# A change to a kernel

A Trainium2 kernel in raw Bass. Each change is traced through the code before it is run; then its result is given, and at the end why.

## The inputs

From the reference program:

~~~python
kernel_name = 'mk_flamingo_gated_d1_seqx_r4_fad4f6'
~~~

The reference program's inputs, by name, type and shape:

~~~text
x: float32 [8, 512, 256]
ctx_1024: float32 [8, 512, 256]
g_xattn: float32 [1]
g_ffn: float32 [1]
L0_ffn_wq: float32 [256, 256]
L0_ffn_wk: float32 [256, 256]
L0_ffn_wv: float32 [256, 256]
L0_ffn_wo: float32 [256, 256]
L0_ffn_w_router: float32 [256, 8]
L0_ffn_wg: float32 [8, 256, 704]
L0_ffn_wu: float32 [8, 256, 704]
L0_ffn_wd: float32 [8, 704, 256]
L0_ffn_g1: float32 [256]
L0_ffn_g2: float32 [256]
~~~

## The kernel

This version passes the check below. Parts that the changes do not touch are left out, as marked.

~~~python
from contextlib import ExitStack
import math
import numpy as np
import concourse.bass as bass
from concourse import mybir
ALU = mybir.AluOpType
ACT = mybir.ActivationFunctionType
AX = mybir.AxisListType
F32, BF16, F32R = mybir.dt.float32, mybir.dt.bfloat16, mybir.dt.float32r
I32, U32 = mybir.dt.int32, mybir.dt.uint32
P = 128
B, S, D = 8, 512, 256
H, DH = 16, 16
E, F = 8, 704
QT = S // P
DC = D // P
HG = 4
MAX_RING = 3
G = H // HG
KROWS = 6 * DH
STACK_LOADS = 6
NEGROWS = 3
DX = D + 2
T = B * S
NT = T // P
CAP = T + P
TILES = 2 * T // P + E - 1
SPARE = TILES - 2 * T // P
ROWS = E * CAP + SPARE * P
CHUNKS = ((0, 512), (512, 1024), (1024, 2 * F))
UP_RING = 4
SEEN = CHUNKS[1][1] - F
FC = (F + P - 1) // P
FP = FC * P
TAIL = F - (FC - 1) * P
OWNERS = 4
ROW_RING = 4
WG, WD = DC * F, FC * D
WALL = 2 * WG + WD
SCALE = float(DH) ** -0.5
MASKED = -3.0e38
LAST = B - 1
VALUES_AT = 1
UNITS = [("cross", 0), ("cross", 1)] + [unit for b in range(B - 2) for unit in (("cross", b + 2), ("own", b))] + [("own", B - 2), ("own", B - 1)]
UNIT_OF = {unit: u for u, unit in enumerate(UNITS)}
class Step:
    def __init__(self, i):
        self.i = i
    def half(self, n):
        u = 2 * (self.i + 1) + n
        return (*UNITS[u], u) if 0 <= u < len(UNITS) else None
    def wait(self, eng, sem, v):
        if v > 0:
            eng.wait_ge(sem, v)
    def max_of(self, s):
        u = self.half(s // 4)
        return u and (*u, s % 4)
    def main_of(self, s):
        n, g = [(-1, 2), (-1, 3), (0, 0), (0, 1), (0, 2), (0, 3), (1, 0), (1, 1)][s]
        u = self.half(n)
        return u and (*u, g)
    def tail_of(self, s):
        return self.main_of(s - 1) if s else Step(self.i - 1).main_of(7)
    def neg_of(self, s):
        return self.max_of(s - 1) if s else Step(self.i - 1).max_of(7)
STEPS = range(-1, B)
def is_self(which):
    return which != "cross"
def value_tile(which, b):
    return "own" if (which, b) == ("cross", 1) or is_self(which) and b != LAST - 1 else "cross"
def max_slots():
    slots, done = [], 0
    for which, _ in UNITS:
        for many in G * ((4, 2, 2) + (1,) * 8 if which == "own" else (1,) * 16):
            slots.append((done, many))
            done += many
    return slots
MAX_SLOTS = max_slots()
MAX_SLOT_OF = {first + n: (k, n, many) for k, (first, many) in enumerate(MAX_SLOTS) for n in range(many)}
def run_steps(eng, body):
    for i in STEPS:
        body(Step(i))
def at(i, *units):
    return tuple(128 * i + u for u in units)
def stage(i, s):
    return 8 * i + s
BATCHES = range(B)
REGULAR_OWN = range(1, LAST - 1)
X_STATS = {b: at(b - 4, 68) if b > 2 else at(-1, 36) for b in range(2, B)}
X_TURNS = {1: at(-1, 2, 6), 2: at(-1, 50, 54), 3: at(0, 44, 48), **{b: at(b - 3, 4, 8) for b in range(4, B)}}
C_TURNS = {1: at(-1, 26, 30), 2: at(-1, 66, 70), 3: at(0, 52, 56), **{b: at(b - 3, 26, 30) for b in range(4, B)}}
X1_SUMS = {b: at(b - 2, 118, 128) for b in BATCHES} | {0: at(-1, 112, 114), 1: at(0, 46, 48), LAST: at(LAST - 2, 112, 114)}
X1_ENDS = {b: at(b - 1, 4) for b in BATCHES} | {0: at(-1, 116), 1: at(0, 50), LAST: at(LAST - 2, 116)}
HN1_ROWS = {b: at(b - 1, 20) for b in BATCHES} | {0: at(0, 0), 1: at(0, 60), LAST: at(LAST - 1, 0)}
HN1_TURNS = {b: at(b - 1, 72, 76) for b in REGULAR_OWN} | {0: at(0, 4, 8), LAST - 1: at(LAST - 2, 44, 48), LAST: at(LAST - 1, 4, 8)}
Q_HALVES = {b: at(b - 1, 80, 85) for b in REGULAR_OWN} | {0: at(0, 12, 17), LAST - 1: at(LAST - 2, 52, 57), LAST: at(LAST - 1, 12, 17)}
K_HALVES = {b: at(b - 1, 105, 117) for b in REGULAR_OWN} | {0: at(0, 22, 27), LAST - 1: at(LAST - 2, 82, 87), LAST: at(LAST - 1, 22, 27)}
V_HALVES = {b: at(b, 33, 38) for b in BATCHES} | {LAST - 1: at(LAST - 2, 118, 123), LAST: at(LAST - 1, 33, 38)}
ATT_TURNS = {b: at(b + 1, 52, 56) for b in BATCHES} | {LAST - 3: at(LAST - 2, 62, 66), LAST - 1: at(LAST - 1, 114, 118), LAST: at(LAST, 48, 52)}
WO_HALVES = {b: at(b + 1, 60, 66) for b in BATCHES} | {LAST - 3: at(LAST - 2, 70, 75), LAST - 1: at(LAST - 1, 122, 128), LAST: at(LAST, 56, 61)}
H_SUMS = {b: at(b + 1, 63, 69) for b in BATCHES} | {LAST - 3: at(LAST - 2, 73, 78), LAST - 1: at(LAST - 1, 125, 131), LAST: at(LAST, 59, 64)}
H_SQUARES = {b: at(b + 1, 71) for b in BATCHES} | {LAST - 3: at(LAST - 2, 80), LAST - 1: at(LAST, 5), LAST: at(LAST, 66)}
HN2_TURNS = {b: at(b + 1, 90, 94) for b in BATCHES} | {LAST - 3: at(LAST - 2, 94, 98), LAST - 1: at(LAST, 18, 22), LAST: at(LAST, 78, 82)}
LOGITS = {b: at(b + 1, 98) for b in BATCHES} | {LAST - 3: at(LAST - 2, 102), LAST - 1: at(LAST, 27), LAST: at(LAST, 87)}
CHOICES = {b: at(b + 1, 100, 102, 104) for b in BATCHES} | {LAST - 3: at(LAST - 2, 104, 106, 108), LAST - 1: at(LAST, 29, 31, 33),
                                                          LAST: at(LAST, 89, 91, 93)}
RANKS = {b: at(b + 1, 110) for b in BATCHES} | {LAST - 2: at(LAST - 1, 107), LAST - 1: at(LAST, 36), LAST: at(LAST, 96)}
PLACES = {b: at(b + 1, 113, 115, 122) for b in BATCHES} | {LAST - 2: at(LAST - 1, 109, 110, 112), LAST - 1: at(LAST, 39, 40, 41),
                                                         LAST: at(LAST, 98, 99, 100)}
XQ_STAGE = {b: stage(b - 4, 4) if b > 2 else stage(-1, 2) for b in range(2, B)}
X_STAGE = {1: stage(-1, 0), 2: stage(-1, 4), **{b: stage(b - 3, 2 + (b == 3)) for b in range(3, B)}}
C_STAGE = {1: stage(-1, 2), 2: stage(-1, 5), **{b: stage(b - 3, 3 + (b == 3)) for b in range(3, B)}}
V_STAGE = {1: stage(-1, 1), **{b: stage(b - 3, 5) for b in range(2, B)}}
XN_STAGE = {b: stage(b - 1, 0) for b in BATCHES} | {0: stage(-1, 7), 1: stage(0, 3), LAST: stage(LAST - 2, 7)}
ROTATE_STAGES = {b: (stage(b, 0), stage(b, 1), stage(b, 1), stage(b, 2)) for b in REGULAR_OWN} | \
# ... lines 116 to 118 left out
BASE_STAGE = {b: stage(b + 1, 5) for b in BATCHES} | {LAST - 1: stage(LAST, 1), LAST: stage(LAST + 1, 0)}
SCATTER_STAGES = {b: (stage(b + 2, 5), stage(b + 2, 6)) for b in BATCHES} | \
    {LAST - 4: (stage(LAST - 2, 2), stage(LAST - 2, 3)), LAST - 3: (stage(LAST - 1, 2), stage(LAST - 1, 4)),
     LAST - 2: (stage(LAST - 1, 7), stage(LAST, 0)), LAST - 1: (stage(LAST, 3),) * 2, LAST: (stage(LAST, 7),) * 2}
PIECES_IN_STEP = {-1: (0, 0, 1, 1, 1, 1, 1, 1), 0: (2, 0, 0, 0, 1, 2, 2, 2), LAST - 2: (0, 0, 2, 2, 0, 0, 2, 1),
                  LAST - 1: (2, 0, 0, 2, 1, 2, 2, 1), LAST: (0,) * 8}
def pieces_in(st):
    count = lambda n: PIECES_IN_STEP.get(n // 8, (0, 0, 0, 2, 3, 2, 1, 0))[n % 8]
    done = sum(count(n) for n in range(stage(-1, 0), st))
    return range(done, done + count(st))
def times(table, width=1):
    return {u + w: (b, c, w) for b, row in table.items() for c, u in enumerate(row) for w in range(width)}
def due(table, unit):
    rows = ((b, row if isinstance(row, tuple) else (row,)) for b, row in sorted(table.items()))
    return [(b, c) for b, row in rows for c, st in enumerate(row) if st == unit]
def aux_turns():
    named = (("x", X_TURNS), ("c", C_TURNS), ("hn1", HN1_TURNS), ("q", Q_HALVES), ("k", K_HALVES), ("v", V_HALVES),
             ("att", ATT_TURNS), ("wo", WO_HALVES), ("hn2", HN2_TURNS), ("lg", LOGITS), ("rank", RANKS))
    begun = sorted((u, (name, b, c)) for name, table in named for b, row in table.items() for c, u in enumerate(row))
    assert len({u for u, _ in begun}) == len(begun)
    return {use: n for n, (_, use) in enumerate(begun)}
AUX_TURN = aux_turns()
def parts_order(ahead, name):
    o = (0, 2)["qk".index(name)]
    fills = [(ahead[b], "x" if name == "q" else "c", b) for b in ahead] + [(ROTATE_STAGES[b][o], "oq" if name == "q" else "ok", b) for b in BATCHES]
    return [(kind, b) for _, kind, b in sorted(fills)]
PARTS_ORDER = {"q": parts_order({0: stage(-2, 0), **X_STAGE}, "q"), "k": parts_order({0: stage(-2, 0), **C_STAGE}, "k")}
def parts_made(name, b, c, n):
    by_halves = name[0] == "o" or b == 0
    return b * 6 + 3 * c + n + 1 if by_halves else b * 6 + 2 * (n + 1)
def reads_before(step, s, kind):
    of = Step.tail_of if kind == "tail" else Step.neg_of
    cur, s = step, s - 1
    while True:
        while s >= 0:
            u = of(cur, s)
            if u:
                return u[2] * G + u[3] + 1
            s -= 1
        if cur.i <= -2:
            return 0
        cur, s = Step(cur.i - 1), 7
def host_constants():
    p = np.arange(P)
    upper = np.where(p[None, :] > p[:, None], MASKED, 0.0)
    squares = np.stack([
        np.eye(P),
        upper,
        upper.T,
        (p[:, None] < p[None, :]) * 1.0,
        np.ones((P, P)),
    ], 1).astype(np.float32)
    inv_freq = 1.0 / 10000.0 ** (np.arange(0, DH, 2, dtype=np.float32) / DH)
    freqs = np.einsum("i,j->ij", np.arange(S, dtype=np.float32), inv_freq)
    emb = np.concatenate([freqs, freqs], -1)
    sign = np.where(np.arange(DH) < DH // 2, -1.0, 1.0).astype(np.float32)
    rope = np.stack([np.tile(np.cos(emb).T, (P // DH, 1)), np.tile((np.sin(emb) * sign).T, (P // DH, 1))], 1)
    small = np.zeros((P, 2 * E + QT), np.float32)
    small[:, :E] = np.arange(E)
    small[:, E:2 * E] = np.arange(E) * CAP
    small[:, 2 * E:] = p[:, None] + P * np.arange(QT)[None, :]
    return squares, rope.astype(np.float32), small
def table_constants():
    return np.repeat(np.arange(TILES, dtype=np.float32), E)[None]
def flamingo_block(nc, x, ctx, g_xattn, g_ffn, wq, wk, wv, wo, w_router, wg, wu, wd, g1, g2, out):
    squares, rope, small = host_constants()
# ... lines 185 to 190 left out
    def scratch(name, shape, dt=F32):
        return nc.dram_tensor(name, shape, dt, kind="Internal").ap()
# ... lines 193 to 201 left out
    with outer:
        def sb(name, shape, dt=F32, stack=None):
            return (stack or outer).enter_context(nc.sbuf_tensor(name, list(shape), dt))
        def sem(name, stack=None):
            return (stack or outer).enter_context(nc.semaphore(name))
# ... lines 207 to 212 left out
        def one(name, *shape, dt=F32):
            return sb(name, (1, *shape), dt)
# ... lines 215 to 218 left out
        with ExitStack() as st:
            def s1(name, *shape, dt=F32):
                return sb(name, (P, *shape), dt, st)
# ... lines 222 to 228 left out
            def placed(name, at, *shape, dt=F32):
                return nc.alloc_sbuf_tensor_at(name, [P, *shape], dt, offset=at)
            def next_place():
                return (nc.sbuf_base + 31) // 32 * 32
# ... lines 233 to 236 left out
            def inside(name, quarter, at, *shape, dt=F32):
                size = math.prod(shape) * (2 if dt == BF16 else 4)
                assert at + size <= 4 * (WALL - D)
                return placed(name, weights_at + 4 * quarter * WALL + at, *shape, dt=dt)
            q_stack = [inside(f"q_stack{g}", 2, g * 2 * HG * S, HG, S, dt=BF16) for g in range(G)]
            k_stack = [inside(f"k_stack{g}", 3, g * 2 * HG * S, HG, S, dt=BF16) for g in range(G)]
            v_of = {"cross": inside("v_cross", 0, 0, QT, H, 32), "own": s1("v_own", QT, H, 32)}
            x_in, ctx_in = (inside(n, 0, 4 * (QT * H * 32 + k * QT * D), QT, D) for k, n in enumerate(("x_in", "ctx_in")))
            xq = s1("xq", QT, D)
# ... lines 246 to 266 left out
            neg_rest = s1("neg_rest", 2, HG * QT)
            neg_parts = s1("neg_parts", 2, NEGROWS, HG * QT, dt=BF16)
            neg_rows = sb("neg_rows", (NEGROWS * HG * QT, P), BF16, st)
            recip = s1("recip", HG * QT)
            st_x, mv_x = s1("st_x", QT, 6), s1("mv_x", QT, 2)
# ... lines 272 to 283 left out
            def bank(name, dt=F32, n=512):
                return st.enter_context(nc.psum_tensor(name, [P, n], dt))
# ... lines 286 to 289 left out
            turn_b = turn_ps[:, :].bitcast(BF16)
            names = """ld_id ld_sq ld_gate ld_const ld_w ld_pad ready_c ready_b ready_k ready_v wq_scaled gate_mm gate_act first_full first_free
                max_mm max_red neg_split neg_tr neg_ev neg_dma
                key_mm exp_done pv_mm out_ev post_tr post_norm post_rc
                x_ld ctx_ld xa_ld kept_ld kept_st base_st x_stat x_rstd x_norm v_cross aux_full aux_free
                x1_stat x1_rstd x1_norm dve pool xn_done
                rope_cos rope_used x_parts c_parts oq_parts ok_parts x_st0 x_st1 c_st0 c_st1 oq_st0 oq_st1 ok_st0 ok_st1
# ... lines 297 to 302 left out
                def __init__(self, eng, s):
                    self.eng, self.s, self.n = eng, s, 0
                def link(self, ins):
                    ins.then_inc(self.s, 1)
                    self.n += 1
                    self.eng.wait_ge(self.s, self.n)
            def over(eng, sem_, v):
                if v > 0:
                    eng.wait_ge(sem_, v)
            FIRST_TURNS = [("c", 0), ("c", 1), ("x", 0), ("x", 1)]
            first_ps = [max_ps[0], max_ps[1], max_ps[2], key_ps[0]]
            def stored(eng, kind, n):
                for c in range(DC):
                    over(eng, m[f"{kind}_st{c}"], n * 48)
            def parts_gone(eng, name, kind, b):
                order = PARTS_ORDER[name]
                earlier = order[:order.index((kind, b))]
                for each in sorted({k for k, _ in earlier}):
                    stored(eng, each, sum(k == each for k, _ in earlier))
            def aux_full(eng, name, b, c):
                if b == 0 and name in "xc":
                    eng.wait_ge(m["first_full"], FIRST_TURNS.index((name, c)) + 1)
                else:
                    eng.wait_ge(m["aux_full"], AUX_TURN[name, b, c] + 1)
            def aux_free(eng, name, b, c):
                if b == 0 and name in "xc":
                    eng.wait_ge(m["first_free"], FIRST_TURNS.index((name, c)) + 1)
                else:
                    eng.wait_ge(m["aux_free"], AUX_TURN[name, b, c] + 1)
            def aux_turn(eng, name, b, c):
                if AUX_TURN[name, b, c]:
                    eng.wait_ge(m["aux_free"], AUX_TURN[name, b, c])
            def values_read(eng, which, b):
                u = UNIT_OF[which, b]
                users = [n for n, unit in enumerate(UNITS[:u]) if value_tile(*unit) == value_tile(which, b)]
                if users:
                    eng.wait_ge(m["pv_mm"], (users[-1] + 1) * (G * 16))
            def expert_stage():
# ... lines 341 to 355 left out
                W_LOADS = 4 * 16
                def chunk(j, k):
                    return up_ps[(len(CHUNKS) * j + k) % UP_RING]
                def landed(j):
                    return 16 * (j // ROW_RING + 1)
                def added(j):
                    return 16 * (j // 2 + 2)
                def wait(eng, s_, v):
                    if v > 0:
                        eng.wait_ge(s_, v)
                def sync(sp, first):
                    def load_expert(e, par):
                        dst = weights[:, par * 2 * WALL:(par + 1) * 2 * WALL].rearrange("p (a n) -> p a n", a=2)
                        last = 2 * WG + (FC - 1) * D
                        for n in range(2):
                            sp.wait_ge(w_part_st[n], (e + 1) * (len(pieces) // 2) * 16)
                        for rows_, part_ in ((P, slice(0, 2 * WG)), (P, slice(2 * WG, last)), (TAIL, slice(last, WALL))):
                            sp.dma_start(dst[0:rows_, :, part_].bitcast(F32), w_split[e][0:rows_, :, part_]).then_inc(t_["w_ld"], 16)
                        sp.dma_start(dst[TAIL:P, 0, last:WALL].bitcast(F32), w_split[e][0:TAIL, 0, last:WALL]).then_inc(t_["w_ld"], 16)
                    if first:
                        for kind in ("x", "c", "oq", "ok"):
                            stored(sp, kind, B)
                        sp.wait_ge(m["x_norm"], B)
                        sp.wait_ge(m["v_cross"], B)
                        sp.wait_ge(m["pv_mm"], 16 * G * UNIT_OF["own", LAST])
                        load_expert(0, 0)
# ... lines 382 to 399 left out
                    def add_up(j):
                        old = [pool.value_load(old_i[n][0:1, j:j + 1], min_val=16, max_val=added(TILES)) for n in range(2)]
                        pool.wait_ge(t_["y_done"], j + 2)
                        pool.wait_ge(far_st[0], old[0])
                        pool.wait_ge(far_st[1], old[1])
                        pool.wait_ge(far_st[j % 2], added(j - 2))
                        g_.indirect_dma_start(out=out_rows, out_offset=bass.IndirectOffsetOnAxis(ap=whose[j % OWNERS][:, 0:1], axis=0),
                                              in_=part[j % OWNERS][:, :], in_offset=None, compute_op=ALU.add,
                                              bounds_check=T - 1, oob_is_err=False).then_inc(far_st[j % 2], 16)
# ... lines 409 to 414 left out
                    def owner(j):
                        wait(dve, x_ld[j % ROW_RING], landed(j))
                        if j >= OWNERS:
                            dve.wait_ge(far_st[j % 2], added(j - OWNERS))
                        v.tensor_copy(whose[j % OWNERS][:, :], rows_sb[j % ROW_RING][:, D:D + 1])
                        v.tensor_copy(weight[j % OWNERS][:, :], rows_sb[j % ROW_RING][:, D + 1:DX]).then_inc(t_["owner"], 1)
                    def rows_low(j):
                        dve.wait_ge(t_["x_ev"], j * DC + DC)
                        for c in range(DC):
                            v.scalar_tensor_tensor(out=rows_t[:, 1, c, :], in0=rows_ps[:, c * P:(c + 1) * P], scalar=g2_sb[:, c:c + 1],
                                                   in1=rows_t[:, 0, c, :], op0=ALU.mult, op1=ALU.subtract).then_inc(t_["x_lo"], 1)
                    def weighted(j):
                        dve.wait_ge(t_["y_mm"], j + 1)
                        dve.wait_ge(t_["owner"], j + 1)
                        if j >= OWNERS:
                            dve.wait_ge(far_st[j % 2], added(j - OWNERS))
                        v.tensor_scalar(part[j % OWNERS][:, :], y_ps[:, 0:D], weight[j % OWNERS][:, 0:1], None, ALU.mult).then_inc(t_["y_done"], 1)
# ... lines 432 to 458 left out
                    def load(j):
                        at = act.value_load(row_i[0:1, j:j + 1], min_val=0, max_val=ROWS - P)
                        act.dma_start(rows_sb[j % ROW_RING][:, :], rows_in[bass.ds(at, P), :]).then_inc(x_ld[j % ROW_RING], 16)
                    def rows(j):
                        act.wait_ge(t_["x_tr"], j + 1)
                        wait(act, t_["up_mm"], j * 3)
                        for c in range(DC):
                            act.activation(rows_t[:, 0, c, :], rows_ps[:, c * P:(c + 1) * P], ACT.Identity, scale=g2_sb[:, c:c + 1]).then_inc(t_["x_ev"], 1)
# ... lines 467 to 490 left out
                def tensor(pe):
                    mm, tr = nc.tensor.matmul, nc.tensor.transpose
                    def reg(tab, j, most_):
                        return pe.value_load(tab[0:1, j:j + 1], min_val=0, max_val=most_)
                    def turn_rows(j):
                        wait(pe, t_["x_ev"], j * DC)
                        wait(pe, t_["x_lo"], j * DC)
                        pe.wait_ge(x_ld[j % ROW_RING], landed(j))
                        for c in range(DC):
                            r = tr(rows_ps[:, c * P:(c + 1) * P], rows_sb[j % ROW_RING][:, c * P:(c + 1) * P], ident[:, :])
                        r.then_inc(t_["x_tr"], 1)
                    PASSES = ((0, 0), (0, 1), (1, 0))
                    def free(q):
                        j, k = divmod(q, len(CHUNKS))
                        if q >= 0 and k < 2:
                            pe.wait_ge(t_["silu"], j * 2 + (k + 1))
                        if q >= 0 and k:
                            pe.wait_ge(t_["hid"], j * 2 + k)
# ... lines 509 to 521 left out
                    def turn_hidden(j):
                        wait(pe, t_["hid_hi"], j * 2)
                        wait(pe, t_["hid_lo"], j * 2)
                        pe.wait_ge(t_["begun"], 1)
                        for k in range(FC):
                            if k == 0:
                                pe.wait_ge(t_["hid"], j * 2 + 1)
                            if k * P + P > SEEN and (k - 1) * P + P <= SEEN:
                                pe.wait_ge(t_["hid"], j * 2 + 2)
                            r = tr(hid_ps[k // 4][:, (k % 4) * P:(k % 4 + 1) * P], hidden[:, k * P:(k + 1) * P], ident[:, :])
                            if k == 3 or k == FC - 1:
                                r.then_inc(t_["hid_tr"], 1)
                    def down(j):
                        off = reg(w_off, j, 2 * WALL)
                        pe.wait_ge(t_["y_done"], j + 1)
                        for k in range(FC):
                            if k in (0, 4):
                                pe.wait_ge(t_["hid_lo"], j * 2 + (1 if k == 0 else 2))
                            for a, w_ in PASSES if k < FC - 1 else PASSES[0:2]:
                                r = mm(y_ps[:, 0:D], hidden_t[:, a, k, :], weights[:, bass.ds(off + (w_ * WALL + 2 * WG + k * D), D)],
                                       start=(k == 0 and (a, w_) == PASSES[0]), stop=(k == FC - 1 and w_ == 1))
                        r.then_inc(t_["y_mm"], 1)
# ... lines 544 to 557 left out
            def end_rows(eng, n):
                for e in range(n, E, 2):
                    at_ = eng.value_load(pad_i[0:1, e:e + 1], min_val=0, max_val=ROWS - P)
                    eng.dma_start(rows_in[bass.ds(at_, P), :], padding[:, :]).then_inc(m["pad"], 16)
            block = st.enter_context(nc.Block())
            @block.sync
            def _(sp):
# ... lines 565 to 568 left out
                def load_x(b):
                    over(sp, m["x_norm"], b)
                    sp.dma_start(x_in[:, :, :], x_d[b]).then_inc(m["x_ld"], 16)
                def load_ctx(b):
                    aux_full(sp, "c", b - 1, DC - 1)
                    over(sp, m["v_cross"], b)
                    sp.dma_start(ctx_in[:, :, :], ctx_d[b]).then_inc(m["ctx_ld"], 16)
                def load_stack(unit, g, sides="qk"):
# ... lines 577 to 584 left out
                    for stack, src, r0, n, first_, same in ((q_stack, q_d, 0, 3, 0, False), (q_stack, q_d, 3, 2, 0, False), (q_stack, q_d, 5, 1, 0, False),
                                                            (k_stack, k_d, 0, 3, 0, True), (k_stack, k_d, 3, 2, 1, True), (k_stack, k_d, 5, 1, 2, True)):
                        if ("k" if same else "q") not in sides:
                            continue
# ... lines 589 to 593 left out
                def store_part(o, name, b, c, part):
                    over(sp, m[name + "_parts"], parts_made(name, b, c, part))
                    dst = parts_d["own" if name[0] == "o" else "cross", o][b][part, :, c * 8:(c + 1) * 8, :]
                    sp.dma_start(dst.rearrange("d h t -> h d t"), parts[o][:, part, c, :]).then_inc(m[f"{name}_st{c}"], 16)
                def store_parts(o, name, b):
                    for part in range(3):
                        for c in range(DC):
                            store_part(o, name, b, c, part)
                def store_half(o, name, b, c):
                    for part in range(3):
                        store_part(o, name, b, c, part)
                def keep(b):
                    sp.wait_ge(m["xn_done"], b + 1)
                    sp.dma_start(kept_d[b, 0], x1[:, :, :]).then_inc(m["kept_st"], 16)
                    sp.dma_start(kept_d[b, 1], xn[:, :, :]).then_inc(m["kept_st"], 16)
                def load_x1(b):
                    over(sp, m["kept_st"], b * 32)
                    over(sp, m["xn_done"], b)
                    sp.dma_start(x1[:, :, :], x_d[b]).then_inc(m["xa_ld"], 16)
                def load_kept(b):
                    sp.wait_ge(m["kept_st"], (b + 1) * 32)
                    if b == 0:
                        sp.wait_ge(m["ready_c"], 1)
                        sp.wait_ge(m["gate_mm"], 1)
                    over(sp, m["h_base"], b)
                    over(sp, m["base_st"], b * 16)
                    for n in range(2):
                        sp.dma_start(kept[:, n, :, :], kept_d[b, n]).then_inc(m["kept_ld"], 16)
                def send_base(b):
                    sp.wait_ge(m["h_base"], b + 1)
                    sp.dma_start(out_d[b], kept[:, 0, :, :]).then_inc(m["base_st"], 16)
                def send_neg(step, s):
                    unit = step.neg_of(s)
                    if unit:
                        n = unit[2] * G + unit[3]
                        sp.wait_ge(m["neg_ev"], n + 1)
                        sp.dma_start(q_stack[unit[3]][KROWS:KROWS + NEGROWS, :, :], neg_rows[:, :]).then_inc(m["neg_dma"], 16)
                def first_step(step):
                    load_x1(0)
# ... lines 633 to 752 left out
            def _(pe):
                mm = nc.tensor.matmul
                tr = nc.tensor.transpose
                def max_unit(step, unit, qt, hd):
# ... lines 757 to 767 left out
                    ps = max_ps[slot % MAX_RING][:, place_ * keys:(place_ + 1) * keys]
                    r = mm(ps[:, 0:keys], q_stack[g][0:KROWS, hd, qt * P:(qt + 1) * P], k_stack[g][0:KROWS, hd, 0:keys],
                           start=True, stop=not own)
                    if own:
                        r = mm(ps[:, qt * P:keys], ident_b, mask_qk, start=False, stop=True)
                    r.then_inc(m["max_mm"], 1)
                def key_unit(step, unit, kt, hd):
# ... lines 775 to 782 left out
                    ps = key_ps[j % 2]
                    r = mm(ps[:, q0:S], k_stack[g][0:KROWS + NEGROWS, hd, kt * P:(kt + 1) * P],
                           q_stack[g][0:KROWS + NEGROWS, hd, q0:S], start=True, stop=not own)
                    if own:
                        r = mm(ps[:, q0:q0 + P], ident_b, mask_kq, start=False, stop=True)
                    r.then_inc(m["key_mm"], 1)
                def value_unit(step, unit, kt, hd):
# ... lines 790 to 793 left out
                    if kt == 0 and hd == 0:
                        step.wait(pe, m["out_ev"], n)
                        if g == 0:
                            if own:
                                aux_free(pe, "v", b, DC - 1)
                            else:
                                step.wait(pe, m["v_cross"], b + 1)
                    q0 = kt * P if own else 0
                    mm(pv_ps[32 * hd:32 * hd + 32, q0:S], v_of[value_tile(which, b)][:, kt, g * HG + hd, :],
                       probs[:, kt % 2, hd, q0:S], start=(kt == 0), stop=(kt == QT - 1), skip_group_check=True)\
                        .then_inc(m["pv_mm"], 1)
                def neg_turn(step, s):
                    unit = step.neg_of(s)
                    if not unit:
                        return
                    n = unit[2] * G + unit[3]
                    step.wait(pe, m["neg_split"], n + 1)
                    step.wait(pe, m["neg_ev"], n)
                    step.wait(pe, m["post_norm"], reads_before(step, s, "tail"))
                    tr(turn_b[0:NEGROWS * HG * QT, 0:P], neg_parts[:, unit[3] % 2, :, :].rearrange("p a b -> p (a b)"), ident_b)\
                        .then_inc(m["neg_tr"], 1)
                def post_turn(step, s):
                    unit = step.tail_of(s)
                    if not unit:
                        return
                    n = unit[2] * G + unit[3]
                    step.wait(pe, m["out_ev"], n + 1)
                    step.wait(pe, m["post_norm"], n)
                    step.wait(pe, m["neg_ev"], reads_before(step, s + 1, "neg"))
                    for qt in range(QT):
                        r = tr(turn_ps[:, qt * P:(qt + 1) * P], out_t[:, qt * P:(qt + 1) * P], ident[:, :])
                    r.then_inc(m["post_tr"], 1)
                def turn(name, b, c, src):
                    aux_turn(pe, name, b, c)
                    for t in range(QT):
                        r = tr(aux[:, t * P:(t + 1) * P], src[:, t, c * P:(c + 1) * P], ident[:, :])
                    r.then_inc(m["aux_full"], 1)
                def project(name, b, o, c, w, src):
                    if c == 0:
                        aux_turn(pe, name, b, o)
                    r = mm(aux[:, :], w[:, c, o * P:(o + 1) * P], src[:, c, :], start=(c == 0), stop=(c == DC - 1))
                    if c == DC - 1:
                        r.then_inc(m["aux_full"], 1)
                def project_rows(name, b, t, src, w):
                    if t % 2 == 0:
                        aux_turn(pe, name, b, t // 2)
                    for c in range(DC):
                        r = mm(aux[:, (t % 2) * D:(t % 2 + 1) * D], src[:, c, t * P:(t + 1) * P], w[:, c, :],
                               start=(c == 0), stop=(c == DC - 1))
                    if t % 2:
                        r.then_inc(m["aux_full"], 1)
# ... lines 845 to 938 left out
                pe.wait_ge(m["ready_b"], 4)
                pe.wait_ge(m["ready_k"], G)
                pe.wait_ge(m["ready_c"], 1)
                run_steps(pe, body)
                expert_tensor(pe)
            @block.scalar
            def _(act):
# ... lines 946 to 948 left out
                def exp_unit(step, unit, kt, hd):
                    which, b, u, g = unit
                    n = u * G + g
                    j = HG * kt + hd
                    step.wait(act, m["key_mm"], n * 16 + (j + 1))
                    step.wait(act, m["pv_mm"], n * 16 + (HG * (kt - 2) + hd + 1))
                    q0 = kt * P if is_self(which) else 0
                    act.activation(probs[:, kt % 2, hd, q0:S], key_ps[j % 2][:, q0:S], ACT.Exp).then_inc(m["exp_done"], 1)
                def evacuate(name, b, c, dst, scale=1.0):
                    aux_full(act, name, b, c)
                    plain = isinstance(scale, float)
                    act.activation(dst[:, c, :], aux[:, :], ACT.Copy if plain else ACT.Identity, scale=scale if plain else scale[:, c:c + 1])\
                        .then_inc(m["aux_free"], 1)
# ... lines 962 to 1012 left out
                def body(step):
                    for s in range(8):
                        mn, tail, ng = step.main_of(s), step.tail_of(s), step.neg_of(s)
                        for kt in range(QT):
# ... lines 1017 to 1021 left out
                            if kt == 2 and ng:
                                n = ng[2] * G + ng[3]
                                step.wait(act, m["neg_tr"], n + 1)
                                step.wait(act, m["neg_dma"], n * 16)
                                act.activation(neg_rows[:, :], turn_b[0:NEGROWS * HG * QT, 0:P], ACT.Copy).then_inc(m["neg_ev"], 1)
                            for hd in range(HG):
                                extra(128 * step.i + 16 * s + HG * kt + hd)
# ... lines 1029 to 1042 left out
            def _(dve):
# ... lines 1044 to 1047 left out
                v.memset(half[:, :], -0.5)
                v.memset(padding[:, D:D + 1], float(T))
                v.memset(padding[:, D + 1:DX], 0.0)
                v.memset(padding[:, 0:D], 0.0).then_inc(m["ready_v"], 1)
# ... lines 1052 to 1082 left out
                def split(src, dst, c, rest_, done, n):
                    v.tensor_copy(dst[:, 0, c, :], src[:, c, :]).then_inc(m[done], 1)
                    dve.wait_ge(m[done], n + 1)
                    chain.link(v.tensor_tensor(rest_[:, c, :], src[:, c, :], dst[:, 0, c, :], ALU.subtract))
                    v.tensor_copy(dst[:, 1, c, :], rest_[:, c, :]).then_inc(m[done], 1)
                    dve.wait_ge(m[done], n + 2)
                    v.tensor_tensor(dst[:, 2, c, :], rest_[:, c, :], dst[:, 1, c, :], ALU.subtract).then_inc(m[done], 1)
                    dve.wait_ge(m[done], n + 3)
                def rotation(o, b, c):
                    k = 2 * "qk".index(o) + c
                    aux_full(dve, o, b, c)
                    over(dve, m["rope_used"], 4 * (b - 1) + k + 1)
                    v.tensor_tensor(with_cos[o][:, c, :], aux[:, :], rope_sb[:, 0, :], ALU.mult).then_inc(m["rope_cos"], 1)
                    swap = [(p + DH // 2) % DH + (p // DH) * DH for p in range(32)]
                    v.stream_shuffle(out=turned[o][:, c, :], in_=aux[:, :], mask=swap).then_inc(m["aux_free"], 1)
                def x_moments():
                    for t in range(QT):
                        r = v.bn_aggr(mv_x[:, t, :], st_x[:, t, :])
                    r.then_inc(m["x_stat"], 1)
# ... lines 1102 to 1127 left out
                def place(b, c):
# ... lines 1129 to 1146 left out
                    if c == 2:
# ... lines 1148 to 1155 left out
                        chain.link(v.tensor_scalar(weight[:, b % 2, :, :].rearrange("p a b -> p (a b)"),
                                                   mix[:, :, :].rearrange("p a b -> p (a b)"), gate[:, 1:2], None, ALU.mult))
                        v.tensor_scalar(token[:, :], token[:, :], float(S), None, ALU.add).then_inc(m["route"], 1)
                def extra(u):
                    if u - 3 in q_halves:
# ... lines 1161 to 1214 left out
                def table(v, chain):
# ... lines 1216 to 1228 left out
                    v.tensor_copy(pad_i[:, :], end_f).then_inc(m["pad_at"], 1)
                    link(v.tensor_scalar(full_i, count[0:1, :], float(P - 1), None, ALU.add))
                    link(v.tensor_scalar(full_i, full_i, P.bit_length() - 1, None, ALU.logical_shift_right))
                    link(v.tensor_copy(full_f, full_i))
# ... lines 1233 to 1235 left out
                    wide = lambda a: a.rearrange("p (t e) -> p t e", t=1).broadcast_to([1, TILES, E])
                    link(v.tensor_tensor(passed, wide(cum), tile_no, ALU.is_le))
                    link(v.tensor_reduce(expert_f, passed, op=ALU.add, axis=AX.X))
                    link(v.tensor_scalar(expert_f, expert_f, float(E - 1), None, ALU.min))
                    link(v.tensor_copy(expert_i[:, :], expert_f))
                    link(v.tensor_scalar(skip, full_f, -float(P), float(CAP), ALU.mult, ALU.add))
                    link(v.tensor_tensor(among, wide(skip), passed, ALU.mult))
                    link(v.tensor_reduce(row_f, among, op=ALU.add, axis=AX.X))
                    link(v.tensor_scalar(float_f, tile_no[:, :, 0:1].rearrange("p t e -> p (t e)"), float(P), None, ALU.mult))
                    link(v.tensor_tensor(row_i[:, :], row_f, float_f, ALU.add))
                    link(v.tensor_scalar(int_a, expert_i[:, :], 1, None, ALU.bitwise_and))
                    link(v.tensor_copy(float_f, int_a))
                    v.tensor_scalar(w_off[:, :], float_f, float(2 * WALL), None, ALU.mult).then_inc(m["table"], 1)
                    dve.wait_ge(m["table"], 1)
                    link(v.tensor_tensor(among, wide(full_f), passed, ALU.mult))
                    link(v.tensor_reduce(start_f, among, op=ALU.add, axis=AX.X))
                    for n in range(2):
                        link(v.tensor_scalar(int_a, start_f, float(1 - n), None, ALU.add))
                        link(v.tensor_scalar(int_b, int_a, 1, None, ALU.logical_shift_right))
                        link(v.tensor_copy(float_f, int_b))
                        link(v.tensor_scalar(old_i[n][:, :], float_f, 16.0, 16.0, ALU.mult, ALU.add))
                    v.tensor_scalar(cum_i[:, :], cum, 1.0, None, ALU.add).then_inc(m["table"], 1)
                    dve.wait_ge(m["table"], 2)
                def body(step):
                    for s in range(8):
                        mx, tail = step.max_of(s), step.tail_of(s)
                        for kt in range(QT):
                            for hd in range(HG):
                                extra(128 * step.i + 16 * s + HG * kt + hd)
                                if (kt, hd) == (3, 1) and tail:
                                    post_norm(step, tail)
                                if mx:
                                    reduce_unit(step, mx, kt, hd)
                dve.wait_ge(m["x_ld"], 16)
                for t in range(QT):
                    r = v.bn_stats(st_x[:, t, :], x_in[:, t, :])
                chain.link(r)
                x_moments()
                aux_free(dve, "c", 0, 0)
                split(flat_k, parts["k"], 0, turned["k"], "c_parts", 0)
                for c in range(DC):
                    aux_free(dve, "x", 0, c)
                    split(flat_q, parts["q"], c, turned["q"], "x_parts", 3 * c)
                dve.wait_ge(m["ld_sq"], 16)
                v.tensor_copy(squares_b[:, :, :], squares_sb[:, :, :]).then_inc(m["ready_c"], 1)
                dve.wait_ge(m["x_ld"], 32)
                dve.wait_ge(m["x_norm"], 1)
                for t in range(QT):
                    r = v.bn_stats(st_x[:, t, :], x_in[:, t, :])
                chain.link(r)
                x_moments()
                dve.wait_ge(m["ld_const"], 16 * 4)
                v.tensor_copy(token[:, :], small_sb[:, 2 * E:2 * E + QT])
                run_steps(dve, body)
                table(v, chain)
                expert_vector(dve)
            @block.gpsimd
            def _(pool):
                g_ = nc.gpsimd
                chain = Chain(pool, m["pool"])
                for n, kind in enumerate(("cross", "own")):
                    g_.memset(v_of[kind][:, :, :, DH + 1:32], 0.0).then_inc(m["ready_b"], 1)
                    pool.wait_ge(m["ready_b"], 2 * n + 1)
                    g_.memset(v_of[kind][:, :, :, DH:DH + 1], 1.0).then_inc(m["ready_b"], 1)
                    pool.wait_ge(m["ready_b"], 2 * n + 2)
                for g in range(G):
                    g_.memset(k_stack[g][KROWS:KROWS + NEGROWS, :, :], 1.0).then_inc(m["ready_k"], 1)
                    pool.wait_ge(m["ready_k"], g + 1)
                pool.wait_ge(m["ready_v"], 1)
                def split(o, name, src, b, cs=None, src_read=None):
                    done, dst = name + "_parts", parts[o]
                    flat = lambda a: a.rearrange("p a b -> p (a b)")
                    pick = (lambda a: flat(a)) if cs is None else (lambda a: a[:, cs, :])
                    s_, r = pick(src[:, :, :]), pick(rest[:, :, :])
                    p_ = [pick(dst[:, n, :, :]) for n in range(3)]
                    by, n = (2, b * 6) if cs is None else (1, b * 6 + 3 * cs)
                    if not cs:
                        parts_gone(pool, o, name, b)
                    g_.tensor_scalar(p_[0], s_, 1.0, 0.0, ALU.mult, ALU.add).then_inc(m[done], by)
                    pool.wait_ge(m[done], n + by)
                    left = g_.tensor_tensor(r, s_, p_[0], ALU.subtract)
                    if src_read is None:
                        chain.link(left)
                    else:
                        left.then_inc(m["rope_used"], 1)
                        pool.wait_ge(m["rope_used"], src_read)
                    g_.tensor_scalar(p_[1], r, 1.0, 0.0, ALU.mult, ALU.add).then_inc(m[done], by)
                    pool.wait_ge(m[done], n + 2 * by)
                    g_.tensor_tensor(p_[2], r, p_[1], ALU.subtract).then_inc(m[done], by)
                    pool.wait_ge(m[done], n + 3 * by)
                def load_piece(n):
                    e, k = n // len(pieces), n % len(pieces)
                    w_, row, many, _, width = pieces[k]
                    n_rows = min(many * P, w_.shape[1] - row)
                    rows_ = min(P, n_rows)
                    g_.dma_start(w_in[0:rows_, n % 2, 0:width].rearrange("p (n f) -> p n f", n=many),
                                 w_[e][row:row + n_rows, :].rearrange("(n p) f -> p n f", p=rows_)).then_inc(w_in_ld[n % 2], 16)
                def split_piece(n):
                    e, k = n // len(pieces), n % len(pieces)
                    _, _, _, at_, width = pieces[k]
                    pool.wait_ge(w_in_ld[n % 2], (n // 2 + 1) * 16)
                    over(pool, w_part_st[n % 2], n // 2 * 16)
                    whole, high, low = w_in[:, n % 2, 0:width], w_parts[:, n % 2, 0, 0:width], w_parts[:, n % 2, 1, 0:width]
                    chain.link(g_.tensor_scalar(high, whole, 1.0, 0.0, ALU.mult, ALU.add))
                    chain.link(g_.tensor_tensor(low, whole, high, ALU.subtract))
                    if n < E * len(pieces) - 2:
                        load_piece(n + 2)
                    g_.dma_start(w_split[e][:, :, at_:at_ + width], w_parts[:, n % 2, :, 0:width].bitcast(F32)).then_inc(w_part_st[n % 2], 16)
                def rsqrt(dst, src, scale, eps):
                    chain.link(g_.tensor_scalar(tmp_r[:, :].rearrange("p (a b) -> p a b", b=1), src, scale, eps, ALU.mult, ALU.add))
                    return g_.tensor_tensor(dst, tmp_r[:, :], half[:, 0:QT], ALU.pow)
                def less(k, mv):
                    chain.link(g_.tensor_scalar(less_mean[:, k, :].rearrange("p (a b) -> p a b", b=1), mv[:, :, 0:1], -1.0, 0.0, ALU.mult, ALU.add))
                def normalise(k, dst, src, rstd, done):
                    for t in range(QT):
                        r = g_.tensor_scalar(dst[:, t, :], src[:, t, :], less_mean[:, k, t:t + 1], rstd[:, t:t + 1], ALU.add, ALU.mult)
                    r.then_inc(m[done], 1)
                def split_neg(step, unit):
                    n, g2 = unit[2] * G + unit[3], unit[3] % 2
                    src = neg[:, g2, :, :].rearrange("p a b -> p (a b)")
                    rest_, part = neg_rest[:, g2, :], lambda a: neg_parts[:, g2, a, :]
                    step.wait(pool, m["max_red"], (n + 1) * 16)
                    step.wait(pool, m["neg_tr"], n - 1)
                    chain.link(g_.tensor_scalar(part(0), src, 1.0, 0.0, ALU.mult, ALU.add))
                    chain.link(g_.tensor_tensor(rest_, src, part(0), ALU.subtract))
                    chain.link(g_.tensor_scalar(part(1), rest_, 1.0, 0.0, ALU.mult, ALU.add))
                    g_.tensor_tensor(part(2), rest_, part(1), ALU.subtract).then_inc(m["neg_split"], 1)
                def rotate(b, k):
                    o, c = "qk"[k // 2], k % 2
                    over(pool, m["rope_cos"], 4 * b + k + 1)
                    aux_free(pool, o, b, c)
                    chain.link(g_.tensor_tensor(turned[o][:, c, :], turned[o][:, c, :], rope_sb[:, 1, :], ALU.mult))
                    chain.link(g_.tensor_tensor(turned[o][:, c, :], turned[o][:, c, :], with_cos[o][:, c, :], ALU.add))
                    split(o, "o" + o, turned[o], b, c, 4 * b + k + 1)
                def x_rows(b):
                    pool.wait_ge(m["x_stat"], b + 1)
                    less(0, mv_x)
                    rsqrt(r_x[:, :], mv_x[:, :, 1:2], 1.0, 1e-5).then_inc(m["x_rstd"], 1)
                    pool.wait_ge(m["x_rstd"], b + 1)
                    if b:
                        aux_full(pool, "x", b - 1, DC - 1)
                    normalise(0, xq, x_in, r_x, "x_norm")
                def values(b):
                    values_read(pool, "cross", b)
                    pool.wait_ge(m["ctx_ld"], (b + 1) * 16)
                    g_.tensor_scalar(v_of[value_tile("cross", b)][:, :, :, 0:DH].rearrange("p t h d -> p (t h) d"),
                                     ctx_in[:, :, :].rearrange("p t (h d) -> p (t h) d", d=DH), 1.0, 0.0, ALU.mult, ALU.add)\
                        .then_inc(m["v_cross"], 1)
                def hn2_rows(b):
                    pool.wait_ge(m["h_sq"], (b + 1) * QT)
# ... lines 1386 to 1399 left out
                def base_rows(b):
                    pool.wait_ge(m["h_norm"], b + 1)
                    aux_free(pool, "wo", b, DC - 1)
                    pool.wait_ge(m["kept_ld"], (b + 1) * 32)
                    chain.link(g_.tensor_scalar(h[:, :, :], h[:, :, :], gate[:, 1:2], 0.0, ALU.mult, ALU.add))
                    g_.tensor_tensor(kept[:, 0, :, :], h[:, :, :], kept[:, 0, :, :], ALU.add).then_inc(m["h_base"], 1)
                def x1_rows(b):
                    pool.wait_ge(m["x1_stat"], b + 1)
                    over(pool, m["x1_norm"], b)
                    less(1, mv_1)
                    chain.link(rsqrt(r_1[:, 0:QT], mv_1[:, :, 1:2], 1.0, 1e-5))
                    var = mv_1[:, :, 1:2].rearrange("p a b -> p (a b)")
                    chain.link(g_.tensor_tensor(tmp_r[:, :], var, r_1[:, 0:QT], ALU.mult))
                    chain.link(g_.tensor_tensor(tmp_r[:, :], tmp_r[:, :], r_1[:, 0:QT], ALU.mult))
                    rsqrt(r_1[:, QT:2 * QT], tmp_r[:, :].rearrange("p (a b) -> p a b", b=1), 1.0, 1e-6).then_inc(m["x1_rstd"], 1)
                    pool.wait_ge(m["x1_rstd"], b + 1)
                    normalise(1, xn, x1, r_1, "xn_done")
                def scatter(b, k):
                    pool.wait_ge(m["route"], b + 1)
                    if b == LAST:
                        pool.wait_ge(m["hn2_twice"], 1)
                    pool.wait_ge(m["h_norm"], b + 1)
                    rows_ = hn2[(b + (b == LAST and k)) % 2]
                    over(pool, m["scat"], b * (2 * QT * 16) + (k * (QT * 16) if b < LAST else 0))
                    chain.link(g_.tensor_copy(rows_[:, :, D + 1:DX], weight[:, b % 2, k, :].rearrange("p (t e) -> p t e", e=1)))
                    for t in range(QT):
                        g_.indirect_dma_start(
                            out=rows_in, out_offset=bass.IndirectOffsetOnAxis(ap=pos_i[:, b % 2, k * QT + t:k * QT + t + 1], axis=0),
                            in_=rows_[:, t, :], in_offset=None).then_inc(m["scat"], 16)
                def body(step):
                    for s in range(8):
                        now = stage(step.i, s)
                        soon = s in (0, 5)
                        if soon:
                            for b, _ in due(HN2_STAGE, now):
                                hn2_rows(b)
                        for b, k in due(ROTATE_STAGES, now):
                            rotate(b, k)
                        for b, _ in due(XN_STAGE, now):
                            x1_rows(b)
                        for b, _ in due(X_STAGE, now):
                            aux_free(pool, "x", b, DC - 1)
                            split("q", "x", flat_q, b)
                        for b, _ in due(C_STAGE, now):
                            aux_free(pool, "c", b, DC - 1)
                            split("k", "c", flat_k, b)
                        for b, _ in due(XQ_STAGE, now):
                            x_rows(b)
                        ng = Step(step.i + 1).neg_of(0) if s == 7 else step.neg_of(s + 1)
                        for n in pieces_in(now)[:-1]:
                            split_piece(n)
                        if not soon:
                            for b, _ in due(HN2_STAGE, now):
                                hn2_rows(b)
                        for b, _ in due(BASE_STAGE, now):
                            base_rows(b)
                        if ng:
                            split_neg(step, ng)
                        for b, _ in due(V_STAGE, now):
                            values(b)
                        for b, k in due(SCATTER_STAGES, now):
                            scatter(b, k)
                        for n in pieces_in(now)[-1:]:
                            split_piece(n)
                x_rows(0)
                aux_free(pool, "c", 0, 1)
                pool.wait_ge(m["c_parts"], 3)
                split("k", "c", flat_k, 0, 1)
                values(0)
                x_rows(1)
                pool.wait_ge(m["ld_w"], 16 * 5)
                flat_w = w_sb["wq"][:, :, :].rearrange("p c n -> p (c n)")
                g_.tensor_scalar(flat_w, flat_w, SCALE, 0.0, ALU.mult, ALU.add).then_inc(m["wq_scaled"], 1)
                for n in range(2):
                    load_piece(n)
                run_steps(pool, body)
                base_rows(LAST)
                expert_gpsimd(pool)
_INS = ["x", "ctx_1024", "g_xattn", "g_ffn", "L0_ffn_wq", "L0_ffn_wk", "L0_ffn_wv", "L0_ffn_wo", "L0_ffn_w_router",
        "L0_ffn_wg", "L0_ffn_wu", "L0_ffn_wd", "L0_ffn_g1", "L0_ffn_g2"]
def kernel(**inputs):
    import concourse.bacc as bacc
    from concourse.bass_utils import run_bass_kernel_spmd
    nc = bacc.Bacc("TRN2", target_bir_lowering=False, num_devices=1)
    arrays, args = {}, []
    for name in _INS:
        a = np.ascontiguousarray(inputs[name])
        arrays[f"in_{name}"] = a
        args.append(nc.dram_tensor(f"in_{name}", a.shape, mybir.dt.from_np(a.dtype), kind="ExternalInput").ap())
    out = nc.dram_tensor("out_0", (B, S, D), F32, kind="ExternalOutput").ap()
    flamingo_block(nc, *args, out)
    r = run_bass_kernel_spmd(nc, [arrays], core_ids=[0])
    return r.results[0]["out_0"]
~~~

## The check

Each version is built for the chip and then run in the instruction-level simulator with its race detector on. The run must end, and the outputs must be finite and agree with the reference within bounds. A version can fail by a data race, a semaphore race, a deadlock, NaN or inf, wrong values, a read of memory that it has not written, or a refusal by the build. The simulator fills memory that was never written with NaN and refuses most reads of bytes that still belong to an earlier tile.

## Change 1, to the kernel above

~~~diff
--- before.py
+++ after.py
@@ -41,6 +41,7 @@
 MASKED = -3.0e38
 LAST = B - 1
 VALUES_AT = 1
+PAIR_OF_ONES = float(np.array([0x3F803F80], np.uint32).view(np.float32)[0])
 UNITS = [("cross", 0), ("cross", 1)] + [unit for b in range(B - 2) for unit in (("cross", b + 2), ("own", b))] + [("own", B - 2), ("own", B - 1)]
 UNIT_OF = {unit: u for u, unit in enumerate(UNITS)}
 class Step:
@@ -1298,9 +1299,6 @@
                     pool.wait_ge(m["ready_b"], 2 * n + 1)
                     g_.memset(v_of[kind][:, :, :, DH:DH + 1], 1.0).then_inc(m["ready_b"], 1)
                     pool.wait_ge(m["ready_b"], 2 * n + 2)
-                for g in range(G):
-                    g_.memset(k_stack[g][KROWS:KROWS + NEGROWS, :, :], 1.0).then_inc(m["ready_k"], 1)
-                    pool.wait_ge(m["ready_k"], g + 1)
                 pool.wait_ge(m["ready_v"], 1)
                 def split(o, name, src, b, cs=None, src_read=None):
                     done, dst = name + "_parts", parts[o]
@@ -1466,6 +1464,11 @@
                 pool.wait_ge(m["c_parts"], 3)
                 split("k", "c", flat_k, 0, 1)
                 values(0)
+                pool.wait_ge(m["v_cross"], 1)
+                for g in range(G):
+                    ones_row = k_stack[g][KROWS:KROWS + NEGROWS, :, :].rearrange("p h t -> p (h t)").bitcast(F32)
+                    g_.memset(ones_row, PAIR_OF_ONES).then_inc(m["ready_k"], 1)
+                    pool.wait_ge(m["ready_k"], g + 1)
                 x_rows(1)
                 pool.wait_ge(m["ld_w"], 16 * 5)
                 flat_w = w_sb["wq"][:, :, :].rearrange("p c n -> p (c n)")
~~~

### Trace

1. The hunks.
 - Hunk 1 adds a host constant `PAIR_OF_ONES`: word 0x3F803F80 viewed as fp32.
 - Hunk 2 removes, from the gpsimd preamble, the four memsets of `k_stack[g][96:99]` with their `ready_k` increments and waits. `pool.wait_ge(m["ready_v"], 1)` stays.
 - Hunk 3 adds, after `values(0)` and before `x_rows(1)`, a wait on `v_cross` for 1, then for g in 0..3 a memset through an F32 view of the same rows, an increment of `ready_k` and a wait on it.

2. The value. BF16 1.0 is 0x3F80, so both halves of 0x3F803F80 are 1.0 whatever the byte order. As fp32 the word is finite, about 1.00194. `float(...)` widens it to a Python double exactly and it narrows back to the same 32 bits. The output is fp32, so no rounding touches the word. The bytes equal those of the old memset.

3. The shape. `k_stack[g]` is `HG, S` = 4 x 512 bf16, or 2048 elements and 4096 bytes per partition. The slice takes h and t whole, so `"p h t -> p (h t)"` merges contiguous dims: [3, 2048] bf16, and [3, 1024] fp32 after `bitcast(F32)`. Does a widening cast hold on a slice starting at partition 96? 4096 bytes is a whole number of words, and the partition step becomes 1024 words, so row 96 starts at the same byte. The passing code also has a `bitcast(F32)` of a slice that starts at a nonzero partition, `dst[TAIL:P, 0, last:WALL].bitcast(F32)`, though that one does not widen.

4. Alignment and engine. Offsets inside quarter 3 are g*4096 bytes and the quarter begins at 4*3*WALL = 52224 bytes past `weights_at`; both divide by 4. The definition of `weights_at` is left out, but fp32 tensors `x_in` and `ctx_in` are placed in the same region at `weights_at` plus multiples of 4. Memset of SBUF is a GpSimd operation and PSUM is not involved.

5. Could another buffer occupy those bytes between the old and the new time? Quarter 3 has 4*(4352-256) = 16384 bytes usable under the `inside` assertion; four stacks of 4096 fill it exactly. `x_in`, `ctx_in` and `v_cross` lie in quarter 0, `q_stack` in quarter 2. No printed early tenant shares quarter 3. The expert weights arrive only after `pv_mm` reaches 16*G*`UNIT_OF["own", LAST]` and the other end waits.

6. Do other writes meet these rows? `load_stack` sends 3, 2 and 1 groups of DH rows, KROWS = 96 in all, to `k_stack`; its destination lines are left out, but the row counts stop at 96. `send_neg` writes rows 96..98 of `q_stack`, not `k_stack`. The late memsets therefore share no partition with those loads.

7. Readers. `max_unit` takes `k_stack[g][0:KROWS]`, without the ones. `key_unit` reads `0:KROWS + NEGROWS`. It is run from the step body, and PE executes `pe.wait_ge(m["ready_k"], G)` before `run_steps(pe, body)`. Values of `ready_k` go 1, 2, 3, 4, each from a completed memset, so 4 still means all four stacks.

8. Can the later signal close a cycle? Before the first memset Pool needs from elsewhere: `ready_v` 1 (DVE), `x_stat` 1 (DVE, from `x_ld`), `first_free` for c 0 1, `c_parts` 3 (the DVE `split` of c half 0), and `ctx_ld` 16. PE's transposes of the first turns must precede its `ready_k` wait: it also waits there for `ready_c`, which DVE raises only after `aux_free` of c 0 0 and x 0 0/1, fed by those turns. The preamble of PE is left out, but this order was already required by `ready_c`. `parts_gone` for c, b = 0 finds no earlier entry. Nothing printed in Pool's prefix depends on `ready_k`. The left-out lines of `first_step` and `load_stack` are not judged.

9. Neighbours on Pool. `values(0)` increments `v_cross` once, so the added wait for 1 is met by its completion and cannot starve. The Trainium skill's GPSIMD page warns that consecutive Pool instructions are no barrier between the cores; the memsets read nothing and each is waited for. `x_rows(1)` then uses `x_stat`, `mv_x` and `xq`, disjoint from `k_stack`.

10. What went with the removed waits? They held only `ready_k`. The `v_of` memsets keep their `ready_b` waits to 4, so `values` writing columns 0:DH is unaffected, and `ready_v` still covers `half` before `rsqrt`.

11. Weighing. The bytes are the same, the place exclusive, the reader gated. The riskiest access is `key_unit`'s read of rows 96..98 after a late write, closed by `pe.wait_ge(m["ready_k"], G)`. The residual doubt is a left-out wait on `ready_k` ahead of a load that Pool needs. The forecast is a pass.

Verdict before the run: it passes the check (chance of passing: 92 in 100).

### Result

The version passed the check. It also gave the right result on a Trainium2 chip.

## Why change 1 passed

A near version failed with a data race:

~~~text
RaceCondition: Serialization hazard (Pool instruction with Q7 core 6 writing SBUF partitions 96-111 then Pool instruction with Q7 core 0 writing SBUF partitions 96-111): the earlier instruction is Pool instruction #21 and engine Pool is only synchronized with Pool instructions through #20 when the current instruction issues; two Q7 cores both reading, or both writing, the same 16 SBUF partitions at the same time can corrupt data and hang the Pool engine (seen on trn2 hardware). Make the Pool engine wait for the earlier instruction's completion before it issues the current one.
Earlier instruction:
[cut]
~~~

From that version to this one:

~~~diff
--- before.py
+++ after.py
@@ -1465,4 +1465,5 @@
                 split("k", "c", flat_k, 0, 1)
                 values(0)
+                pool.wait_ge(m["v_cross"], 1)
                 for g in range(G):
                     ones_row = k_stack[g][KROWS:KROWS + NEGROWS, :, :].rearrange("p h t -> p (h t)").bitcast(F32)
~~~

The riskiest place is the handover on Pool from `values(0)` to the first moved memset. `values(0)` writes an operand starting at partition 0, so core 6 writes partitions 96-111. `ones_row` starts at partition `KROWS` = 96, so core 0 writes partitions 96, 97 and 98. Two different cores thus write in one 16-partition group, though at different bytes. The added `pool.wait_ge(m["v_cross"], 1)` holds the memset until `values(0)` has completed, since that instruction carries the `v_cross` increment.

The near version lacks only that line. Its message names core 6, then core 0, on partitions 96-111, with Pool synchronized only through #20. The printed part does not name the pair, but the code fixes it: the memset for g = 0 is the first Pool instruction that starts at partition 96, and `values(0)` just before it is left without a completion wait, while the `split` before that ends in one. The rule comes from the message, not from overlapping bytes. The message also reports corruption and Pool hangs from this hazard on trn2 hardware; the near version was not run on a chip.

In the original kernel the memsets followed `pool.wait_ge(m["ready_b"], 2 * n + 2)`, which covered the preceding Pool memset. On the other side, `pool.wait_ge(m["ready_k"], g + 1)` protects `x_rows(1)`. The passing run is free of the hazard in the simulator, and the version gave the right result on the chip.

The trace in hindsight. The forecast was right, but the deciding hazard was not closed by its stated reason. Step 9 looked at the correct neighbours and set it aside with "the memsets read nothing and each is waited for". That is true and does not help: the hazard also exists between two writes, and the wait needed is on the instruction before the first memset. Step 9 noted the `v_cross` wait only as unable to starve. Step 11 therefore named `key_unit`'s read as the riskiest access.

52224, 16384, 4096 and 96 recount correctly. Steps 5, 6 and 8 rested partly on left-out lines; the pass settles their doubts about tenants of quarter 3, load rows and a cycle through `ready_k`. Step 8's remark on `parts_gone` describes a call that is not made there: `split("k", "c", flat_k, 0, 1)` has `cs` = 1 and skips it under `if not cs`, which leaves the step's conclusion unchanged.

To carry over. When a Pool instruction whose operand starts at a nonzero partition is moved, check which Q7 core serves each 16-partition group in it and in its Pool neighbours. Where the cores differ, look for a completion wait between them, even if the bytes are disjoint and both only write.
